# Layer-0 front end: three-deep buffering of the transposed hidden rows, new places for the staging tiles and PSUM banks, and more filler matmuls on the tensor engine

A Trainium2 kernel in raw Bass, reviewed for correctness before it was run.

## The reference

~~~python
import numpy as np
import jax
import jax.numpy as jnp
def _softmax(x, axis=-1):
    return jax.nn.softmax(x, axis=axis)
def _gelu(x):
    return jax.nn.gelu(x, approximate=True)
def _silu(x):
    return jax.nn.silu(x)
def _sigmoid(x):
    return jax.nn.sigmoid(x)
def _layernorm(x, axis=-1, eps=1e-05):
    m = jnp.mean(x, axis=axis, keepdims=True)
    v = jnp.var(x, axis=axis, keepdims=True)
    return (x - m) / jnp.sqrt(v + eps)
def _scatter_add(tgt, idx, src, axis=0):
    return tgt.at[idx].add(src)
def _segment_sum(src, seg, n):
    return jax.ops.segment_sum(src, seg, n)
kernel_name = 'mk_adj_preln_d4_adj_r2_de0d44'
def setup_inputs(seed: int=0):
    np.random.seed(seed)
    _w = jnp.asarray
    def _rec_inputs():
        import jax
        import jax.numpy as jnp
        _gk = jax.random.key(seed)
        x = -0.0002928 + 1 * jax.random.normal(jax.random.fold_in(_gk, 1), (2048, 256), jnp.float32)
        _w = (1.0 + jnp.arange(2048, dtype=jnp.float32)) ** (-0.5)
        _w = _w / _w.mean()
        _pij = jnp.clip(0.000976562 * _w[:, None] * _w[None, :], 0.0, 1.0)
        _a = jax.random.uniform(jax.random.fold_in(_gk, 2), (2048, 2048)) < _pij
        _a = jnp.logical_or(_a, jnp.eye(2048, dtype=bool))
        _af = _a.astype(jnp.float32)
        _af = _af * jax.random.uniform(jax.random.fold_in(_gk, 3), (2048, 2048), jnp.float32, 0.05, 1)
        adj = _af
        return (x, adj)
    x, adj = _rec_inputs()
    def _L0_gnn_setup():
        import jax, jax.numpy as jnp
        import numpy as np
        IN_F = 256
        OUT_F = 256
        N = 4096
        key = jax.random.key(seed)
        k1, k2, k3 = jax.random.split(key, 3)
        x = jax.random.normal(k1, (N, IN_F), dtype=jnp.float32)
        graph = jax.random.uniform(k2, (N, N), dtype=jnp.float32)
        std = float(np.sqrt(2.0 / (IN_F + OUT_F)))
        weight = jax.random.normal(k3, (IN_F, OUT_F), dtype=jnp.float32) * std
        bias = jnp.zeros((OUT_F,), dtype=jnp.float32)
        return {'x': x, 'graph': graph, 'weight': weight, 'bias': bias}
    _L0_gnn_all = _L0_gnn_setup()
    _L0_gnn_in = {k: v for k, v in _L0_gnn_all.items() if k in ('weight', 'bias')}
    del _L0_gnn_all
    def _L1_gnn_setup():
        import jax, jax.numpy as jnp
        import numpy as np
        N = 4096
        D = 256
        EPS = 1e-12
        key = jax.random.key(seed)
        k1, k2 = jax.random.split(key)
        cur = jax.random.normal(k1, (N, D), dtype=jnp.float32)
        incidence_m = jax.random.normal(k2, (N, N), dtype=jnp.float32)
        return {'cur': cur, 'incidence_m': incidence_m}
    _L1_gnn_all = _L1_gnn_setup()
    _L1_gnn_in = {k: v for k, v in _L1_gnn_all.items() if k in ()}
    del _L1_gnn_all
    def _L2_gnn_setup():
        import jax, jax.numpy as jnp
        import numpy as np
        N_HEADS = 4
        N_HIDDEN = 256
        SLOPE = 0.01
        NEG = -1000000000.0
        key = jax.random.key(seed)
        k1, k2, k3, k4 = jax.random.split(key, 4)
        N, F_IN = (4096, 256)
        h = jax.random.normal(k1, (N, F_IN), dtype=jnp.float32)
        W = jax.random.normal(k2, (F_IN, N_HIDDEN * N_HEADS), dtype=jnp.float32) * 0.05
        a = jax.random.normal(k3, (N_HEADS, 2 * N_HIDDEN, 1), dtype=jnp.float32) * 0.05
        adj_mat = jnp.where(jax.random.uniform(k4, (N, N)) < 0.01, 0.0, NEG).astype(jnp.float32)
        return {'h': h, 'adj_mat': adj_mat, 'W': W, 'a': a}
    _L2_gnn_all = _L2_gnn_setup()
    _L2_gnn_in = {k: v for k, v in _L2_gnn_all.items() if k in ('W', 'a')}
    del _L2_gnn_all
    def _L3_gnn_setup():
        import jax, jax.numpy as jnp
        import numpy as np
        def _bin_sign(v):
            return jnp.sign(v)
        def _bin_sign_z(v):
            return jnp.maximum(jnp.sign(v), 0.0)
        key = jax.random.key(seed)
        k1, k2, k3 = jax.random.split(key, 3)
        N, D_IN, D_OUT = (4096, 256, 256)
        x = jax.random.normal(k1, (N, D_IN), dtype=jnp.float32)
        support = jax.random.uniform(k2, (N, N), dtype=jnp.float32)
        weight = jax.random.normal(k3, (D_OUT, D_IN), dtype=jnp.float32)
        return {'x': x, 'support': support, 'weight': weight}
    _L3_gnn_all = _L3_gnn_setup()
    _L3_gnn_in = {k: v for k, v in _L3_gnn_all.items() if k in ('weight',)}
    del _L3_gnn_all
    return {'x': x, 'adj': adj, 'L0_gnn_weight': _L0_gnn_in['weight'], 'L0_gnn_bias': _L0_gnn_in['bias'], 'L2_gnn_W': _L2_gnn_in['W'], 'L2_gnn_a': _L2_gnn_in['a'], 'L3_gnn_weight': _L3_gnn_in['weight']}
def reference(x, adj, L0_gnn_weight, L0_gnn_bias, L2_gnn_W, L2_gnn_a, L3_gnn_weight):
    import jax
    import jax.numpy as jnp
    def _L0_gnn_ref(x, graph, weight, bias):
        import jax, jax.numpy as jnp
        import numpy as np
        IN_F = 256
        OUT_F = 256
        N = 4096
        gt = graph.T
        deg = jnp.sum(gt, axis=1)
        d_inv_sqrt = deg ** (-0.5)
        norm = d_inv_sqrt[:, None] * gt * d_inv_sqrt[None, :]
        h = x @ weight
        y = norm @ h + bias
        return y
    def _L1_gnn_ref(cur, incidence_m):
        import jax, jax.numpy as jnp
        import numpy as np
        N = 4096
        D = 256
        EPS = 1e-12
        mask = incidence_m > 0
        head = jax.lax.stop_gradient(mask.astype(incidence_m.dtype))
        head = head / jnp.maximum(jnp.sqrt(jnp.sum(head * head, axis=-1, keepdims=True)), EPS)
        inc = incidence_m + head
        edge_fea = inc @ cur
        edge_degree = jnp.sum(inc, axis=-1, keepdims=True)
        return edge_fea / edge_degree
    def _L2_gnn_ref(h, adj_mat, W, a):
        import jax, jax.numpy as jnp
        import numpy as np
        N_HEADS = 4
        N_HIDDEN = 256
        SLOPE = 0.01
        NEG = -1000000000.0
        N = h.shape[0]
        ht = (h @ W).reshape(N, N_HEADS, N_HIDDEN).transpose(1, 0, 2)
        a_src = a[:, :N_HIDDEN, 0]
        a_dst = a[:, N_HIDDEN:, 0]
        src = jnp.einsum('hnd,hd->hn', ht, a_src)
        dst = jnp.einsum('hnd,hd->hn', ht, a_dst)
        e = jax.nn.leaky_relu(src[:, :, None] + dst[:, None, :], SLOPE) + adj_mat[None]
        att = jax.nn.softmax(e, axis=-1)
        h_prime = jnp.einsum('hij,hjd->hid', att, ht)
        return h_prime.mean(axis=0)
    def _L3_gnn_ref(x, support, weight):
        import jax, jax.numpy as jnp
        import numpy as np
        def _bin_sign(v):
            return jnp.sign(v)
        def _bin_sign_z(v):
            return jnp.maximum(jnp.sign(v), 0.0)
        bw = _bin_sign(weight)
        ba = _bin_sign_z(x)
        xw = ba @ bw.T
        out = support @ xw
        return jax.nn.relu(out)
    h = jnp.maximum(_layernorm(x, axis=-1), 0.0)
    x = x + _L0_gnn_ref(h, adj, L0_gnn_weight, L0_gnn_bias)
    h = jnp.maximum(_layernorm(x, axis=-1), 0.0)
    x = x + _L1_gnn_ref(h, adj)
    h = jnp.maximum(_layernorm(x, axis=-1), 0.0)
    x = x + _L2_gnn_ref(h, adj, L2_gnn_W, L2_gnn_a)
    h = jnp.maximum(_layernorm(x, axis=-1), 0.0)
    x = x + _L3_gnn_ref(h, adj, L3_gnn_weight)
    return x
_drawn_inputs = setup_inputs
def setup_inputs(seed=0):
    import zlib
    import numpy as np
    out = dict(_drawn_inputs(seed))
    spreads = {'L0_gnn_bias': (0.0, 0.1)}
    factors = {}
    for name, (base, spread) in spreads.items():
        noise = np.random.default_rng([zlib.crc32(name.encode()), seed]).standard_normal(out[name].shape)
        drawn = base * np.exp(spread * noise) if base else spread * noise
        out[name] = jnp.asarray(drawn.astype(out[name].dtype))
    for name, factor in factors.items():
        out[name] = (out[name] * factor).astype(out[name].dtype)
    return out
~~~

## The kernel before

This version passed the check below.

Parts that the change does not touch are left out, as marked.

~~~python
from contextlib import ExitStack
import concourse.bass as bass
from concourse import mybir
F32 = mybir.dt.float32
F16 = mybir.dt.float16
ALU = mybir.AluOpType
ACT = mybir.ActivationFunctionType
AX_X = mybir.AxisListType.X
RMAX = bass.bass_isa.ReduceOp.max
P = 128
KB = 1024
ADJ_SCALE = 256.0
H_SCALE = 16.0
W_SCALE = 16.0
P_SCALE = 4096.0
LN_EPS = 1e-5
NORM_EPS = 1e-12
SLOPE = 0.01
def gnn_stack(nc, x_d, adj_d, w0_d, b0_d, w2_d, a2_d, w3_d, out_d):
    N, D = x_d.shape
    NB = N // P
    DC = D // P
    HEADS = a2_d.shape[0]
    HD = HEADS * D
    DE = D + 1
    DS = D + 2
    QB = 4
    NQ = NB // QB
    HALF = N // 2
    HBK = NB // 2
    TG = 4
    SLOTS = 6
    HALVES = 2 * NB
    XP = NB // 4
# ... lines 35 to 37 left out
    at_dram = nc.dram_tensor("adj_t_parts", (NB, P, 2 * N), F16, kind="Internal").ap()
    e_dram = nc.dram_tensor("exp_adj_t", (NB, NB, P, P), F32, kind="Internal").ap()
    u_dram = nc.dram_tensor("u_rows", (NB, HEADS, P), F32, kind="Internal").ap()
    with ExitStack() as ctx:
        def sb(name, shape, dt):
            return ctx.enter_context(nc.sbuf_tensor(name, shape, dt))
        def sem(name):
            return ctx.enter_context(nc.semaphore(name))
        x = sb("x", [P, NB, D], F32)
        ident = sb("ident", [P, P], F32)
        ident16 = sb("ident16", [P, P], F16)
        ones16 = sb("ones16", [P, P], F16)
        row_pair = sb("row_pair", [P, 2, D], F32)
        bias = row_pair[:, 0, :]
# ... lines 52 to 73 left out
        up_i = sb("up_i", [P, NB, HEADS], F32)
        neg_mean = sb("neg_mean", [P, QB], F32)
        inv_l = sb("inv_l", [P, 2, QB], F32)
        ARENA = 184 * KB + 512
        arena = sb("arena", [P, ARENA // 4], F32)
        def view(off, shape, dt):
            size = 4 if dt == F32 else 2
            n = 1
            for s in shape:
                n *= s
            words = (n * size + 3) // 4
            v = arena[:, off // 4:off // 4 + words]
            if dt == F16:
                v = v.bitcast(F16)
            if len(shape) == 1:
                return v
            names = " ".join("abcd"[:len(shape)])
            return v.rearrange(f"p ({names}) -> p {names}", **{"abcd"[k]: s for k, s in enumerate(shape)})
        nat = view(0, [NB, 2, NB, P], F16)
        G0 = 128 * KB
        g_hi = view(G0, [NB, D], F16)
        g_lo = view(G0 + 8 * KB, [NB, D], F16)
        w0_f = view(G0, [DC, D], F32)
        w0_hi = view(G0 + 2 * KB, [DC, D], F16)
        w0_lo = view(G0 + 3 * KB, [DC, D], F16)
        w3_f = view(G0 + 4 * KB, [DC, D], F32)
        w3_s = view(G0 + 6 * KB, [DC, D], F16)
        hrelu = view(G0 + 8 * KB, [2, D], F32)
        h0_t = view(G0 + 10 * KB, [2, 2 * DC, P], F16)
        H1 = 144 * KB
        hw = view(H1, [NB, D], F32)
        h1_hi = view(H1, [NB, DS], F16)
        h1_lo = view(H1 + NB * DS * 2, [NB, D], F16)
        STG = 162 * KB
        stage = view(STG, [4, HALF], F32)
        slots = [view(STG + 4 * KB * k, [HALF], F32) for k in range(5)] + [view(G0 + 12 * KB, [HALF], F32)]
        LN = 178 * KB
        ln_relu = view(LN, [2, D], F32)
        nat_max = view(LN + 2 * KB, [N], F16)
        HT = HEADS * NB * DS * 2
        H2T = 2 * HT + 48 * KB
        at = view(0, [2, 2, NB, P], F16)
        mask = view(16 * KB, [2, NB, P], F16)
        e_out = view(24 * KB, [2, NB, P], F32)
        w2_f = view(56 * KB, [DC, HD], F32)
        a_bc = view(64 * KB, [HEADS * 2 * D], F32)
        wa_junk = view(LN + 2 * KB, [D], F32)
        h2_hi = view(74 * KB, [2, D], F16)
        h2_lo = view(75 * KB, [2, D], F16)
        h2_t = view(H2T, [2 * DC, N], F16)
        w2_hi = view(H2T + 16 * KB, [DC, HD], F16)
        w2_lo = view(H2T + 20 * KB, [DC, HD], F16)
        ht_hi = view(0, [HEADS, NB, DS], F16)
        ht_lo = view(HT, [HEADS, NB, DS], F16)
        PR = 2 * HT
        prob = view(PR, [4, QB * P], F32)
        p_hi = view(PR + 8 * KB, [4, QB * P], F16)
        p_lo = view(PR + 12 * KB, [4, QB * P], F16)
        U = PR + 16 * KB
        u_bc = view(U, [HEADS, N], F32)
        RING3 = U + 32 * KB
        at3 = view(RING3, [4, 2, NB, P], F16)
        ba_loop = view(RING3 + 24 * KB, [QB, D], F16)
        bat_loop = view(RING3 + 26 * KB, [2, 2 * DC, P], F16)
        ba_tail = view(RING3 + 40 * KB, [QB, D], F16)
        bat_tail = view(RING3 + 42 * KB, [2, 2 * DC, P], F16)
        head_out = view(RING3 + 28 * KB, [QB, D], F32)
        xw = view(RING3 + 32 * KB, [NB, D], F16)
        up_t = view(RING3 + 32 * KB, [P], F32)
        e_in = view(RING3 + 40 * KB, [NB, QB * P], F32)
        EARLY = 4
        DINV_PIECES = ((0, 1), (1, 4), (4, 9), (9, NB))
        def row_slot(t):
            return 2 + (4 * t) // 3
        ps = ctx.enter_context(nc.psum_tensor("ps", [P, 8, 512], F32))
        def ps16(bank):
            return ps[:, bank, :].bitcast(F16)
        x_in = [sem(f"x_in{p}") for p in range(4)]
        w0_in = sem("w0_in")
        w3_in = sem("w3_in")
        w2_in = sem("w2_in")
        consts = sem("consts")
        ident_zero = sem("ident_zero")
        slot_in = [sem(f"slot_in{k}") for k in range(SLOTS)]
        half_in = [sem(f"half_in{k}") for k in range(4)]
        nat_hi_done = sem("nat_hi_done")
        nat_lo_done = sem("nat_lo_done")
        deg_done = sem("deg_done")
        max_made = sem("max_made")
        ht_ones = sem("ht_ones")
        sum4 = sem("sum4")
        dv = sem("dv")
        stats_done = sem("stats_done")
        rstd_done = sem("rstd_done")
        w3_signed = sem("w3_signed")
        w3_t_ps = sem("w3_t_ps")
        w3_t_done = sem("w3_t_done")
        w0_hi_done = sem("w0_hi_done")
        w0_lo_done = sem("w0_lo_done")
        relu0 = sem("relu0")
        h0_hi_done = sem("h0_hi_done")
        h0_lo_done = sem("h0_lo_done")
        h0_t_ps = sem("h0_t_ps")
        hw_ps = sem("hw_ps")
        hw_done = sem("hw_done")
        shift_done = sem("shift_done")
# ... lines 180 to 253 left out
        def _(sp):
# ... lines 255 to 270 left out
            def load_pass2(i, b, first):
                for s in range(2):
                    k = 2 * b + s
                    if first:
                        sp.wait_ge(nat_lo_done, HALVES)
                    else:
                        sp.wait_ge(t_ps, 2 * (4 * (i - 1) + k) + 2)
# ... lines 278 to 340 left out
        def _(pool):
            nc.gpsimd.memset(ident[:, :], 0.0).then_inc(ident_zero, 1)
            nc.gpsimd.memset(ones16[:, :], 1.0).then_inc(consts, 1)
            nc.gpsimd.memset(neg_half[:, :], -0.5).then_inc(consts, 1)
            pool.wait_ge(ident_zero, 1)
# ... lines 346 to 375 left out
            pool.wait_ge(dmax_part, 1)
            nc.gpsimd.partition_all_reduce(dmax[:, 1, :], dmax[:, 0, :], P, RMAX).then_inc(dmax_all, 1)
            for group in range(NQ * HEADS - 1):
                q = group // HEADS
                pool.wait_ge(head_scaled, (group + 1) * QB)
                nc.gpsimd.dma_start(x[:, QB * q:QB * (q + 1), :], head_out[:, :, :], accum_op=ALU.add
                                    ).then_inc(head_added, 16)
        @block.tensor
        def _(pe):
            mm = nc.tensor.matmul
            pe.wait_ge(consts, 4)
            def turn_w3():
                pe.wait_ge(w3_signed, 1)
                for c in range(DC):
                    for oc in range(DC):
                        ins = nc.tensor.transpose(ps16(5)[:, (c * DC + oc) * P:(c * DC + oc + 1) * P],
                                                  w3_s[:, oc, c * P:(c + 1) * P], ident16[:, :])
                ins.then_inc(w3_t_ps, 1)
            def degrees(n):
                j, s = n // 2, n % 2
                pe.wait_ge(nat_lo_done, n + 1)
                for a in range(s * HBK, (s + 1) * HBK):
                    for part in range(2):
                        ins = mm(ps[:, 4, a:a + 1], nat[:, a, part, j, :], ones16[:, 0:1], start=False,
                                 stop=(j == NB - 1 and part == 1), skip_group_check=True)
                return ins
            def h0_transposes(t):
                b = t % 2
                pe.wait_ge(relu0, t + 1)
                if t >= 2:
                    pe.wait_ge(h0_lo_done, t - 1)
                for c in range(DC):
                    ins = nc.tensor.transpose(ps[:, b, c * P:(c + 1) * P], hrelu[:, b, c * P:(c + 1) * P],
                                              ident[:, :])
                ins.then_inc(h0_t_ps, 1)
            def h0_products(t):
                b = t % 2
                pe.wait_ge(h0_lo_done, t + 1)
                if t == 0:
                    pe.wait_ge(w0_lo_done, 1)
                if t >= 2:
                    pe.wait_ge(hw_done, t - 1)
                n = 0
                for ha, wb in ((0, w0_hi), (0, w0_lo), (1, w0_hi)):
                    for c in range(DC):
                        ins = mm(ps[:, 2 + b, 0:D], h0_t[:, b, ha * DC + c, :], wb[:, c, :],
                                 start=(n == 0), stop=(n == 5))
                        n += 1
                ins.then_inc(hw_ps, 1)
            mm(ps[:, 4, 0:NB], ones16[:, :], zero16[:, :], start=True, stop=False, skip_group_check=True)
            def unread(count):
                for k in range(count):
                    mm(ps[:, 6, :], ones16[:, :], nat[:, 0, 0, 0:4, :], start=True, stop=True)
            for n in range(HALVES):
                for t in range(NB):
                    if row_slot(t) + 3 == n:
                        h0_products(t)
                    if row_slot(t) == n:
                        h0_transposes(t)
                ins = degrees(n)
                if n == SLOTS + 12:
                    turn_w3()
                if HALVES - 5 <= n < HALVES - 1:
                    unread(3)
            ins.then_inc(deg_done, 1)
            unread(6)
            def layer0(i, first, only=(0, 1)):
                for b in only:
                    ib = 2 * i + b
                    if not first:
                        pe.wait_ge(y_taken, 2 * i + b - 1)
                    for j in range(NB):
                        mm(ps[:, 2 + b, 0:D], nat[:, ib, 0, j, :], g_hi[:, j, :], start=(j == 0), stop=False)
                        mm(ps[:, 2 + b, 0:D], nat[:, ib, 0, j, :], g_lo[:, j, :], start=False, stop=False)
                        ins = mm(ps[:, 2 + b, 0:D], nat[:, ib, 1, j, :], g_hi[:, j, :], start=False,
                                 stop=(j == NB - 1))
                    ins.then_inc(y_ps, 1)
            for j in range(NB):
                pe.wait_ge(g_lo_done, j + 1)
                s, e = (j == 0), (j == NB - 1)
                for b in range(2):
                    mm(ps[:, 2 + b, 0:D], nat[:, b, 0, j, :], g_hi[:, j, :], start=s, stop=False)
                    mm(ps[:, 2 + b, 0:D], nat[:, b, 0, j, :], g_lo[:, j, :], start=False, stop=False)
                    ins = mm(ps[:, 2 + b, 0:D], nat[:, b, 1, j, :], g_hi[:, j, :], start=False, stop=e)
                    if e:
                        ins.then_inc(y_ps, 1)
            with nc.tensor.Fori(1, NB // 2 - 1) as i:
                layer0(i, False)
            def transpose_group(i, b, g, first):
                if g % 2 == 0:
                    k = 2 * b + g // 2
# ... lines 467 to 471 left out
                for a in range(TG):
                    jb = TG * g + a
                    ins = nc.tensor.transpose(ps[:, 4 + g % 2, a * P:(a + 1) * P],
                                              stage[:, 2 * b + g // 2, (jb % HBK) * P:(jb % HBK + 1) * P],
                                              ident[:, :])
                ins.then_inc(t_ps, 1)
            def products1(i, b, g, first):
# ... lines 479 to 482 left out
                for a in range(TG):
# ... lines 484 to 490 left out
                    s, e = (j == 0), (j == NB - 1)
                    mm(ps[:, 2 * b, 0:DE], at[:, b, 0, j, :], h1_hi[:, j, 0:DE], start=s, stop=False)
                    mm(ps[:, 2 * b, 0:D], at[:, b, 0, j, :], h1_lo[:, j, :], start=False, stop=False)
                    mm(ps[:, 2 * b, 0:DE], at[:, b, 1, j, :], h1_hi[:, j, 0:DE], start=False, stop=e)
                    mm(ps[:, 2 * b + 1, 0:D], mask[:, b, j, :], h1_lo[:, j, :], start=s, stop=False,
                       skip_group_check=True)
                    ins = mm(ps[:, 2 * b + 1, 0:DE], mask[:, b, j, :], h1_hi[:, j, 0:DE], start=False, stop=e,
                             skip_group_check=True)
                return ins
            def h2_transposes(t, b):
                pe.wait_ge(h2_hi_done, t + 1)
                pe.wait_ge(h2_lo_done, t + 1)
                for part, src in enumerate((h2_hi, h2_lo)):
                    for c in range(DC):
                        ins = nc.tensor.transpose(ps16(6)[:, (part * DC + c) * P:(part * DC + c + 1) * P],
                                                  src[:, b, c * P:(c + 1) * P], ident16[:, :])
                ins.then_inc(h2_t_ps, 1)
            def scores(t):
                pe.wait_ge(h2_t_done, t + 1)
                n = 0
                for ha, wb in ((0, wa_hi), (0, wa_lo), (1, wa_hi)):
                    for c in range(DC):
                        ins = mm(ps[:, 7, bass.ds(t * (2 * HEADS), 2 * HEADS)],
                                 h2_t[:, ha * DC + c, bass.ds(t * P, P)], wb[:, c, :], start=(n == 0),
                                 stop=(n == 5), skip_group_check=True)
                        n += 1
                ins.then_inc(sd_ps, 1)
# ... lines 518 to 562 left out
            nc.tensor.transpose(ps[0:HEADS * NB, 4, 0:P], up_i[:, :, :].rearrange("p t h -> p (t h)"),
                                ident[:, :]).then_inc(ut_ps, 1)
            with nc.tensor.Fori(1, NB // 2) as i:
                ht_block(i, False)
            def head_products(q, head, first):
                b = head % 2
                group = q * HEADS + head
                for j in range(NB):
# ... lines 571 to 581 left out
                    for r in range(QB):
# ... lines 583 to 586 left out
                        lo = p_lo[:, slot, r * P:(r + 1) * P]
                        mm(ps[:, bank, 0:DE], hi, ht_hi[:, head, j, 0:DE], start=s, stop=False)
                        mm(ps[:, bank, 0:DE], hi, ht_lo[:, head, j, 0:DE], start=False, stop=False)
                        ins = mm(ps[:, bank, 0:DE], lo, ht_hi[:, head, j, 0:DE], start=False, stop=e)
                    ins.then_inc(p_used, 1)
                    if not first and head == 2:
# ... lines 593 to 598 left out
            def binary_turn(q, pair, bank, ba):
                pe.wait_ge(ba_done, QB * q + 2 * pair + 2)
                for k in range(2 * DC):
                    ins = nc.tensor.transpose(ps16(bank)[:, k * P:(k + 1) * P],
                                              ba[:, 2 * pair + k // DC, (k % DC) * P:(k % DC + 1) * P],
                                              ident16[:, :])
                ins.then_inc(ba_t_ps, 1)
            def binary_product(q, pair, bank, bat):
                pe.wait_ge(ba_t_done, 2 * q + pair + 1)
                for k in range(2 * DC):
                    ins = mm(ps[:, bank, (k // DC) * D:(k // DC + 1) * D], bat[:, pair, k, :],
                             bw_t[:, k % DC, :], start=(k % DC == 0), stop=(k % DC == DC - 1))
                ins.then_inc(xw_ps, 1)
# ... lines 612 to 616 left out
            def layer3_products(k, blocks):
                for j in blocks:
                    mm(ps[:, k, 0:D], at3[:, k, 0, j, :], xw[:, j, :], start=(j == 0), stop=False)
                    ins = mm(ps[:, k, 0:D], at3[:, k, 1, j, :], xw[:, j, :], start=False, stop=(j == NB - 1))
                return ins
            pe.wait_ge(xw_done, 2 * (NQ - 1))
# ... lines 623 to 631 left out
            pe.wait_ge(xw_done, 2 * NQ)
            for k in range(4):
                layer3_products(k, range(NB - QB, NB)).then_inc(o_ps, 1)
            with nc.tensor.Fori(1, NB // 4) as i:
                for k in range(4):
                    pe.wait_ge(at3_in[k], 16 * (i + 1))
                    pe.wait_ge(o_done, 4 * (i - 1) + k + 1)
                    layer3_products(k, range(NB)).then_inc(o_ps, 1)
        @block.scalar
        def _(act):
            copy = ACT.Copy
            def adj_high(n):
                j, s = n // 2, n % 2
                act.wait_ge(slot_in[n % SLOTS], 16 * (n // SLOTS + 1))
                nc.scalar.activation(nat[:, s * HBK:(s + 1) * HBK, 0, j, :],
                                     slots[n % SLOTS].rearrange("p (a n) -> p a n", a=HBK), copy,
                                     scale=ADJ_SCALE).then_inc(nat_hi_done, 1)
            def h0_relu(t):
                if t % XP == 0:
                    act.wait_ge(shift_done, t // XP + 1)
                    act.wait_ge(rstd_done, t // XP + 1)
                if t >= 2:
                    act.wait_ge(h0_t_ps, t - 1)
                nc.scalar.activation(hrelu[:, t % 2, :], x[:, t, :], ACT.Relu, bias=neg_shift[:, t:t + 1],
                                     scale=rstd[:, t:t + 1]).then_inc(relu0, 1)
            def h0_high(t):
                act.wait_ge(h0_t_ps, t + 1)
                if t >= 2:
                    act.wait_ge(hw_ps, t - 1)
                nc.scalar.activation(h0_t[:, t % 2, 0:DC, :].rearrange("p a n -> p (a n)"),
                                     ps[:, t % 2, 0:D], copy).then_inc(h0_hi_done, 1)
            def hw_copy(t):
                act.wait_ge(hw_ps, t + 1)
                nc.scalar.activation(hw[:, t, :], ps[:, 2 + t % 2, 0:D], copy,
                                     scale=1.0 / (H_SCALE * W_SCALE)).then_inc(hw_done, 1)
            for n in range(HALVES):
                adj_high(n)
                if n == 2:
                    act.wait_ge(w0_in, 16)
                    nc.scalar.activation(w0_hi, w0_f, copy, scale=W_SCALE).then_inc(w0_hi_done, 1)
                for t in range(NB):
                    if row_slot(t) + 5 == n:
                        hw_copy(t)
                    if row_slot(t) + 1 == n:
                        h0_high(t)
                    if row_slot(t) - 1 == n:
                        h0_relu(t)
                if n == SLOTS + 14:
                    act.wait_ge(w3_t_ps, 1)
                    nc.scalar.activation(bw_t[:, :, :].rearrange("p c d -> p (c d)"), ps16(5)[:, 0:DC * D], copy
                                         ).then_inc(w3_t_done, 1)
            act.wait_ge(hw_done, NB)
            act.wait_ge(hw_ps, NB)
            for t in range(NB):
                for piece, (lo, hi) in enumerate(DINV_PIECES):
                    if t == lo:
                        act.wait_ge(dinv_done, piece + 1)
                nc.scalar.activation(g_hi[:, t, :], hw[:, t, :], copy,
                                     scale=dinv_in[:, t:t + 1]).then_inc(g_hi_done, 1)
            def h1_high(i, b):
                act.wait_ge(relu1, 2 * i + b + 1)
                act.wait_ge(rs1, 2 * i + b + 1)
                nc.scalar.activation(h1_hi[:, 2 * i + b, 0:D], ln_relu[:, b, :], copy,
                                     scale=rstd[:, bass.ds(2 * i + b, 1)]).then_inc(h1_hi_done, 1)
            with nc.scalar.Fori(0, NB // 2 - 1) as i:
                for b in range(2):
                    h1_high(i, b)
            def adj_t_group(i, b, g, first):
# ... lines 700 to 705 left out
                nc.scalar.activation(at[:, b, 0, TG * g:TG * g + TG, :].rearrange("p j n -> p (j n)"),
                                     ps[:, 4 + g % 2, :], copy, scale=ADJ_SCALE).then_inc(at_hi_done, 1)
                nc.scalar.activation(e_out[:, b, TG * g:TG * g + TG, :].rearrange("p j n -> p (j n)"),
                                     ps[:, 4 + g % 2, :], ACT.Exp, bias=amax[:, 2:3]).then_inc(e_done, 1)
            def h2_high(t, b):
                act.wait_ge(relu2, t + 1)
                act.wait_ge(rs2, t + 1)
                nc.scalar.activation(h2_hi[:, b, :], ln_relu[:, b, :], copy,
                                     scale=row_n[:, b, 7:8]).then_inc(h2_hi_done, 1)
            def h2_turned(t):
                act.wait_ge(h2_t_ps, t + 1)
                nc.scalar.activation(h2_t[:, :, bass.ds(t * P, P)],
                                     ps16(6)[:, 0:2 * DC * P].rearrange("p (a n) -> p a n", a=2 * DC), copy
                                     ).then_inc(h2_t_done, 1)
            act.wait_ge(amax_neg, 1)
            act.wait_ge(y_ps, NB - 3)
            for b in range(2):
                for g in (2 * b, 2 * b + 1):
                    adj_t_group(0, 0, g, True)
                h1_high(NB // 2 - 1, b)
            for g in range(NB // TG):
                adj_t_group(0, 1, g, True)
            act.wait_ge(w2_in, 32)
            act.wait_ge(y_ps, NB)
            nc.scalar.activation(w2_hi, w2_f, copy, scale=W_SCALE).then_inc(w2_hi_done, 1)
            def layer1(i):
                for b in range(2):
# ... lines 733 to 765 left out
            act.wait_ge(ut_ps, 1)
            nc.scalar.activation(up_t[0:HEADS * NB, :], ps[0:HEADS * NB, 4, 0:P], copy).then_inc(ut_done, 1)
            with nc.scalar.Fori(1, NB // 2 - 2) as i:
                ht_high(i)
            for pair in range(2):
                for j in (2 * pair, 2 * pair + 1):
                    act.wait_ge(p_done, j + 1)
                    nc.scalar.activation(p_hi[:, j, :], prob[:, j, :], copy).then_inc(p_hi_done, 1)
                ht_high(NB // 2 - 2 + pair)
            def scale_head(group, b, r):
# ... lines 776 to 783 left out
            def binary_input(part, q, r, ba):
                t = QB * q + r
                n = 3 * t
                if part == 1:
                    if q < NQ - 1:
                        act.wait_ge(head_added, 16 * (q + 1) * HEADS)
                    else:
                        act.wait_ge(head_scaled, NQ * HEADS * QB - QB + r + 1)
                    nc.scalar.activation(ba[:, r, :], x[:, t, :], copy, scale=-1.0 / D,
                                         accum_out=neg_mean[:, r:r + 1]).then_inc(ba_chain, 1)
                elif part == 2:
# ... lines 795 to 802 left out
            def binary_turned(q, pair, bat, bank=0):
                act.wait_ge(ba_t_ps, 2 * q + pair + 1)
                nc.scalar.activation(bat[:, pair, :, :].rearrange("p k n -> p (k n)"),
                                     ps16(bank + pair)[:, 0:2 * DC * P], copy).then_inc(ba_t_done, 1)
            def binary_out(q, pair, bank=2):
                act.wait_ge(xw_ps, 2 * q + pair + 1)
                nc.scalar.activation(xw[:, QB * q + 2 * pair:QB * q + 2 * pair + 2, :].rearrange("p t d -> p (t d)"),
                                     ps[:, bank + pair, :], copy, scale=1.0 / ADJ_SCALE).then_inc(xw_done, 1)
            def head_high(q, hp, b, first, norms=False, turns=False):
                head = 2 * hp + b
                group = q * HEADS + head
                for j in range(EARLY if first else 0, NB):
                    step = group * NB + j
                    act.wait_ge(p_done, step + 1)
                    if not (first and j < 4):
                        act.wait_ge(p_used, step - 3)
                    nc.scalar.activation(p_hi[:, j % 4, :], prob[:, j % 4, :], copy).then_inc(p_hi_done, 1)
                    if not first and 4 <= j < 4 + QB:
                        scale_head(group - 1, 1 - b, j - 4)
# ... lines 822 to 845 left out
        def _(dve):
# ... lines 847 to 854 left out
            def sign_w3():
                dve.wait_ge(w3_in, 32)
                link(v.tensor_scalar(w3_s, w3_f, 0.0, None, ALU.is_lt))
                v.scalar_tensor_tensor(w3_s, w3_f, 0.0, w3_s, ALU.is_gt, ALU.subtract).then_inc(w3_signed, 1)
            def x_stats(p):
                dve.wait_ge(x_in[p], 16)
                for t in range(XP * p, XP * p + XP):
                    ins = v.bn_stats(stats[:, t, :], x[:, t, :])
                link(ins)
                for t in range(XP * p, XP * p + XP):
                    ins = v.bn_aggr(mean_var[:, t, :], stats[:, t, :])
                link(ins)
                v.tensor_scalar(var_eps[:, XP * p:XP * p + XP], mean_var[:, XP * p:XP * p + XP, 1], LN_EPS,
                                H_SCALE ** -2, ALU.add, ALU.mult).then_inc(stats_done, 1)
            def x_shift(p):
                dve.wait_ge(rstd_done, p + 1)
                v.scalar_tensor_tensor(neg_shift[:, XP * p:XP * p + XP], mean_var[:, XP * p:XP * p + XP, 0], -1.0,
                                       rstd[:, XP * p:XP * p + XP], ALU.mult, ALU.mult).then_inc(shift_done, 1)
            def adj_low(n):
                j, s = n // 2, n % 2
                dve.wait_ge(nat_hi_done, n + 1)
                v.scalar_tensor_tensor(nat[:, s * HBK:(s + 1) * HBK, 1, j, :],
                                       slots[n % SLOTS].rearrange("p (a n) -> p a n", a=HBK), ADJ_SCALE,
                                       nat[:, s * HBK:(s + 1) * HBK, 0, j, :], ALU.mult, ALU.subtract
                                       ).then_inc(nat_lo_done, 1)
            def h0_low(t):
                dve.wait_ge(h0_hi_done, t + 1)
                v.tensor_tensor(h0_t[:, t % 2, DC:2 * DC, :].rearrange("p a n -> p (a n)"), ps[:, t % 2, 0:D],
                                h0_t[:, t % 2, 0:DC, :].rearrange("p a n -> p (a n)"), ALU.subtract
                                ).then_inc(h0_lo_done, 1)
            for p in range(4):
                x_stats(p)
            for n in range(HALVES):
                adj_low(n)
                if n in (0, 1):
                    x_shift(2 * n)
                    x_shift(2 * n + 1)
                if n == 4:
                    dve.wait_ge(w0_hi_done, 1)
                    v.scalar_tensor_tensor(w0_lo, w0_f, W_SCALE, w0_hi, ALU.mult, ALU.subtract
                                           ).then_inc(w0_lo_done, 1)
                if n == SLOTS + 11:
                    sign_w3()
                for t in range(NB):
                    if row_slot(t) + 2 == n:
                        h0_low(t)
            dve.wait_ge(deg_done, 1)
            v.tensor_scalar(deg[:, :], ps[:, 4, 0:NB], 2.0 ** -16, None, ALU.mult).then_inc(deg_copied, 1)
            dve.wait_ge(hw_done, NB)
            for t in range(NB):
                dve.wait_ge(g_hi_done, t + 1)
                v.scalar_tensor_tensor(g_lo[:, t, :], hw[:, t, :], dinv_in[:, t:t + 1], g_hi[:, t, :],
                                       ALU.mult, ALU.subtract).then_inc(g_lo_done, 1)
            dve.wait_ge(dinv_done, len(DINV_PIECES))
            v.tensor_scalar(dinv_out[:, :], dinv_in[:, :], 2.0 ** -16, None, ALU.mult).then_inc(dinv_scaled, 1)
            dve.wait_ge(dinv_scaled, 1)
# ... lines 911 to 914 left out
            def h1_low(t, b):
                dve.wait_ge(h1_hi_done, t + 1)
                v.scalar_tensor_tensor(h1_lo[:, t, :], ln_relu[:, b, :], rstd[:, bass.ds(t, 1)],
                                       h1_hi[:, t, 0:D], ALU.mult, ALU.subtract).then_inc(h1_lo_done, 1)
            def layer0(t, b, maxima, first=False):
                if maxima:
                    for m in range(2):
                        dve.wait_ge(max_made, 2 * t + m + 1)
                        v.tensor_tensor(nat_max, nat_max,
                                        nat[:, 2 * t + m, 0, :, :].rearrange("p a n -> p (a n)"), ALU.max
                                        ).then_inc(max_made, 1)
                v.tensor_tensor(x[:, t, :], x[:, t, :], bias, ALU.add).then_inc(dl, 1)
# ... lines 927 to 939 left out
                v.tensor_scalar(var_eps[:, bass.ds(t, 1)], mean_var[:, b, 1:2], LN_EPS, H_SCALE ** -2,
                                ALU.add, ALU.mult).then_inc(ve1, 1)
                v.tensor_scalar(ln_relu[:, b, :], x[:, t, :], mean_var[:, b, 0:1], 0.0, ALU.subtract,
                                ALU.max).then_inc(relu1, 1)
            def w2_a(c, heads):
                for h in heads:
                    for side in range(2):
                        k = side * HEADS + h
                        link(v.tensor_tensor_reduce(wa_junk, w2_f[:, c, h * D:(h + 1) * D],
                                                    a_bc[:, (2 * h + side) * D:(2 * h + side + 1) * D],
                                                    W_SCALE, 0.0, ALU.mult, ALU.add, wa[:, c, k:k + 1]))
            layer0(0, 0, True, True)
            layer0(1, 1, True)
            with nc.vector.Fori(1, NB // 4) as i:
                for b in range(2):
                    layer0(2 * i + b, b, True)
            dve.wait_ge(max_made, NB + 1)
            v.tensor_reduce(amax[:, 0:1], nat_max, AX_X, ALU.max).then_inc(amax_part, 1)
# ... lines 958 to 964 left out
            link(v.tensor_copy(wa_hi[:, :, :], wa[:, :, :]))
            v.tensor_tensor(wa_lo[:, :, :], wa[:, :, :], wa_hi[:, :, :], ALU.subtract).then_inc(wa_done, 1)
            dve.wait_ge(amax_all, 1)
            v.tensor_scalar(amax[:, 2:3], amax[:, 1:2], -1.0 / ADJ_SCALE, None, ALU.mult).then_inc(amax_neg, 1)
            def adj_t_group(i, b, g):
                n = 4 * (2 * i + b) + g
                dve.wait_ge(e_done, n + 1)
                v.scalar_tensor_tensor(at[:, b, 1, TG * g:TG * g + TG, :].rearrange("p j n -> p (j n)"),
                                       ps[:, 4 + g % 2, :], ADJ_SCALE,
                                       at[:, b, 0, TG * g:TG * g + TG, :].rearrange("p j n -> p (j n)"),
                                       ALU.mult, ALU.subtract).then_inc(at_lo_done, 1)
                v.tensor_scalar(mask[:, b, TG * g:TG * g + TG, :].rearrange("p j n -> p (j n)"),
                                ps[:, 4 + g % 2, :], 0.0, None, ALU.is_gt).then_inc(mask_done, 1)
# ... lines 978 to 1017 left out
            def h2_low(t, b):
                dve.wait_ge(h2_hi_done, t + 1)
                v.scalar_tensor_tensor(h2_lo[:, b, :], ln_relu[:, b, :], row_n[:, b, 7:8], h2_hi[:, b, :],
                                       ALU.mult, ALU.subtract).then_inc(h2_lo_done, 1)
            def layer1(i, b, low):
                steps = (row_counts, row_sums, row_norm, h2_low)
# ... lines 1024 to 1030 left out
            dve.wait_ge(w2_hi_done, 1)
            v.scalar_tensor_tensor(w2_lo, w2_f, W_SCALE, w2_hi, ALU.mult, ALU.subtract).then_inc(w2_lo_done, 1)
            with nc.vector.Fori(1, NB // 2) as i:
                for b in range(2):
# ... lines 1035 to 1046 left out
            dmax_bc = dmax[:, 1:2, :].broadcast_to([P, NB, HEADS])
            v.tensor_tensor(w_j[:, :, :], sd[:, :, HEADS:2 * HEADS], dmax_bc, ALU.subtract).then_inc(d_shift, 1)
            link(v.tensor_tensor(up_i[:, :, :], sd[:, :, 0:HEADS], dmax_bc, ALU.add))
            v.tensor_scalar(up_i[:, :, :], up_i[:, :, :], 0.0, None, ALU.max).then_inc(up_arg, 1)
# ... lines 1051 to 1058 left out
            v.scalar_tensor_tensor(ht_lo[:, :, :, D], vp_cols, H_SCALE * W_SCALE, ht_hi[:, :, :, D],
                                   ALU.mult, ALU.subtract).then_inc(ht_ones, 1)
            def numerators(q, h, j, step):
                if h == 0 and j % TG == 0:
# ... lines 1063 to 1069 left out
            def ht_low(i):
                for b in range(2):
                    for h in range(HEADS):
# ... lines 1073 to 1075 left out
                        v.scalar_tensor_tensor(ht_lo[:, h, 2 * i + b, 0:D],
                                               ps[:, 2 * b + h // 2, (h % 2) * D:(h % 2 + 1) * D],
                                               vp_j[:, 2 * i + b, h:h + 1], ht_hi[:, h, 2 * i + b, 0:D],
                                               ALU.mult, ALU.subtract).then_inc(ht_lo_done, 1)
            with nc.vector.Fori(0, NB // 2 - 2) as i:
                ht_low(i)
# ... lines 1082 to 1122 left out
_INS = ["x", "adj", "L0_gnn_weight", "L0_gnn_bias", "L2_gnn_W", "L2_gnn_a", "L3_gnn_weight"]
_OUT = ((2048, 256), "float32")
def kernel(**inputs):
# ... lines 1126 to 1131 left out
    for name in _INS:
        a = _np.ascontiguousarray(inputs[name])
        arrays[f"in_{name}_dram"] = a
        args.append(nc.dram_tensor(f"in_{name}_dram", a.shape, _mybir.dt.from_np(a.dtype),
                                   kind="ExternalInput").ap())
    args.append(nc.dram_tensor("out_dram", _OUT[0], _mybir.dt.from_np(_np.dtype(_OUT[1])),
# ... lines 1138 to 1142 left out
~~~

## The change

The first phase interleaves degree sums over the adjacency with the transposes and products of the normalised input rows. The change gives the transposed rows three PSUM banks and three SBUF buffers instead of two, so that the transpose of one row block waits on the block three back. The relu staging tile moves to a free 2 KB of the arena to make room. Discarded matmuls now run at the start and after most degree steps, to keep the tensor engine's clock up, and they write bank 7 because bank 6 holds transposes.

~~~diff
--- before.py
+++ after.py
@@ -97,10 +97,10 @@
         w0_hi = view(G0 + 2 * KB, [DC, D], F16)
         w0_lo = view(G0 + 3 * KB, [DC, D], F16)
         w3_f = view(G0 + 4 * KB, [DC, D], F32)
         w3_s = view(G0 + 6 * KB, [DC, D], F16)
-        hrelu = view(G0 + 8 * KB, [2, D], F32)
-        h0_t = view(G0 + 10 * KB, [2, 2 * DC, P], F16)
+        hrelu = view(160 * KB, [2, D], F32)
+        h0_t = view(G0 + 8 * KB, [3, 2 * DC, P], F16)
         H1 = 144 * KB
         hw = view(H1, [NB, D], F32)
         h1_hi = view(H1, [NB, DS], F16)
         h1_lo = view(H1 + NB * DS * 2, [NB, D], F16)
@@ -141,8 +141,9 @@
         xw = view(RING3 + 32 * KB, [NB, D], F16)
         up_t = view(RING3 + 32 * KB, [P], F32)
         e_in = view(RING3 + 40 * KB, [NB, QB * P], F32)
         EARLY = 4
+        H0_BANK = (0, 1, 6)
         DINV_PIECES = ((0, 1), (1, 4), (4, 9), (9, NB))
         def row_slot(t):
             return 2 + (4 * t) // 3
         ps = ctx.enter_context(nc.psum_tensor("ps", [P, 8, 512], F32))
@@ -399,14 +400,14 @@
                         ins = mm(ps[:, 4, a:a + 1], nat[:, a, part, j, :], ones16[:, 0:1], start=False,
                                  stop=(j == NB - 1 and part == 1), skip_group_check=True)
                 return ins
             def h0_transposes(t):
-                b = t % 2
                 pe.wait_ge(relu0, t + 1)
-                if t >= 2:
-                    pe.wait_ge(h0_lo_done, t - 1)
+                if t >= 3:
+                    pe.wait_ge(h0_lo_done, t - 2)
                 for c in range(DC):
-                    ins = nc.tensor.transpose(ps[:, b, c * P:(c + 1) * P], hrelu[:, b, c * P:(c + 1) * P],
+                    ins = nc.tensor.transpose(ps[:, H0_BANK[t % 3], c * P:(c + 1) * P],
+                                              hrelu[:, t % 2, c * P:(c + 1) * P],
                                               ident[:, :])
                 ins.then_inc(h0_t_ps, 1)
             def h0_products(t):
                 b = t % 2
@@ -417,16 +418,19 @@
                     pe.wait_ge(hw_done, t - 1)
                 n = 0
                 for ha, wb in ((0, w0_hi), (0, w0_lo), (1, w0_hi)):
                     for c in range(DC):
-                        ins = mm(ps[:, 2 + b, 0:D], h0_t[:, b, ha * DC + c, :], wb[:, c, :],
+                        ins = mm(ps[:, 2 + b, 0:D], h0_t[:, t % 3, ha * DC + c, :], wb[:, c, :],
                                  start=(n == 0), stop=(n == 5))
                         n += 1
                 ins.then_inc(hw_ps, 1)
+            for k in range(50):
+                mm(ps[:, 7, 0:P], ones16[:, :], ones16[:, :], start=True, stop=True)
             mm(ps[:, 4, 0:NB], ones16[:, :], zero16[:, :], start=True, stop=False, skip_group_check=True)
             def unread(count):
                 for k in range(count):
-                    mm(ps[:, 6, :], ones16[:, :], nat[:, 0, 0, 0:4, :], start=True, stop=True)
+                    mm(ps[:, 7, :].rearrange("p (a n) -> p a n", a=4), ones16[:, :], nat[:, 0:4, 0, 0, :],
+                       start=True, stop=True)
             for n in range(HALVES):
                 for t in range(NB):
                     if row_slot(t) + 3 == n:
                         h0_products(t)
@@ -434,10 +438,10 @@
                         h0_transposes(t)
                 ins = degrees(n)
                 if n == SLOTS + 12:
                     turn_w3()
-                if HALVES - 5 <= n < HALVES - 1:
-                    unread(3)
+                if 2 <= n < HALVES - 1:
+                    unread(2)
             ins.then_inc(deg_done, 1)
             unread(6)
             def layer0(i, first, only=(0, 1)):
                 for b in only:
@@ -655,12 +659,12 @@
                 nc.scalar.activation(hrelu[:, t % 2, :], x[:, t, :], ACT.Relu, bias=neg_shift[:, t:t + 1],
                                      scale=rstd[:, t:t + 1]).then_inc(relu0, 1)
             def h0_high(t):
                 act.wait_ge(h0_t_ps, t + 1)
-                if t >= 2:
-                    act.wait_ge(hw_ps, t - 1)
-                nc.scalar.activation(h0_t[:, t % 2, 0:DC, :].rearrange("p a n -> p (a n)"),
-                                     ps[:, t % 2, 0:D], copy).then_inc(h0_hi_done, 1)
+                if t >= 3:
+                    act.wait_ge(hw_ps, t - 2)
+                nc.scalar.activation(h0_t[:, t % 3, 0:DC, :].rearrange("p a n -> p (a n)"),
+                                     ps[:, H0_BANK[t % 3], 0:D], copy).then_inc(h0_hi_done, 1)
             def hw_copy(t):
                 act.wait_ge(hw_ps, t + 1)
                 nc.scalar.activation(hw[:, t, :], ps[:, 2 + t % 2, 0:D], copy,
                                      scale=1.0 / (H_SCALE * W_SCALE)).then_inc(hw_done, 1)
@@ -878,10 +882,11 @@
                                        nat[:, s * HBK:(s + 1) * HBK, 0, j, :], ALU.mult, ALU.subtract
                                        ).then_inc(nat_lo_done, 1)
             def h0_low(t):
                 dve.wait_ge(h0_hi_done, t + 1)
-                v.tensor_tensor(h0_t[:, t % 2, DC:2 * DC, :].rearrange("p a n -> p (a n)"), ps[:, t % 2, 0:D],
-                                h0_t[:, t % 2, 0:DC, :].rearrange("p a n -> p (a n)"), ALU.subtract
+                v.tensor_tensor(h0_t[:, t % 3, DC:2 * DC, :].rearrange("p a n -> p (a n)"),
+                                ps[:, H0_BANK[t % 3], 0:D],
+                                h0_t[:, t % 3, 0:DC, :].rearrange("p a n -> p (a n)"), ALU.subtract
                                 ).then_inc(h0_lo_done, 1)
             for p in range(4):
                 x_stats(p)
             for n in range(HALVES):
~~~

## The check

The check is the build for the chip, then a run in the instruction-level simulator with its race detector on. The run must end, and the outputs must be finite and agree with the reference within bounds. The ways it can end:

A. it passes
B. a data race: two accesses to the same memory (SBUF, PSUM or DRAM) that nothing orders, a PSUM bank conflict among them
C. a semaphore race: a wait that different increments can meet, or an increment or clear that is not ordered with a wait and can change what the wait sees
D. deadlock or hang: instructions wait on each other for ever, whether the build finds the cycle, the simulator stops, or the run times out
E. NaN or inf turns up in an output or on the way
F. wrong values: finite, but they differ from the reference by more than the check allows
G. a read of memory that was never written or still holds another tile's data, or an access out of bounds
H. the build refuses the kernel: no space, an operand or instruction that the hardware rules do not allow, or a check of the builder such as low-precision accumulation
I. the chip stops the program with an error

## The review, before the run

**Arena.** `hw` ends at 144+16 = 160 KB and `slots[0]` starts at 162 KB. `hrelu` at 160 KB is 2·256·4 = 2 KB and fits exactly. The new `h0_t` is 3·4·128·2 = 3 KB, at G0+8 to G0+11 KB. It lies above `w3_s` (ends G0+7 KB) and below `slots[5]` (G0+12 KB).

Two of the later tiles that overlap these:
- `h1_lo` starts 8256 bytes into H1 and ends at 160 KB+64, so its last 64 bytes fall on `hrelu`.
- `g_lo` covers `h0_t`.

DVE writes both only after `dve.wait_ge(hw_done, NB)`. That count follows `hw_ps` 16, hence every transpose and product. Safe.

**Transpose banks 0, 1, 6.** `h0_transposes(t)` waits `h0_lo_done >= t - 2`, so `h0_low(t-3)` is done. That is the last reader of the bank, and it waited for ACT's read through `h0_hi_done`. For t = 3 the wait is 1, and block 0 used bank 0. Blocks 0 to 2 need no wait. Bank 6 no longer has another user in this phase; `h2_transposes` takes it much later.

**`h0_t` buffers.** `h0_high(t)` waits `hw_ps >= t - 2`, so `h0_products(t-3)` has read the same buffer. That product had waited for `h0_low(t-3)`, so DVE's read and write are covered too. `h0_low(t)` follows `h0_hi_done` t+1 and inherits this order. All four users index `t % 3`.

**`hrelu`.** It is still two deep. Writer `h0_relu(t)` waits `h0_t_ps >= t - 1`, so transpose t-2 has read it. The reader uses `hrelu[:, t % 2, ...]`. Consistent.

**Banks 2 and 3.** `h0_products` keeps `2 + b` and `hw_done >= t - 1`. Unchanged, and `b` is still defined there.

**Deadlock.** The order on each engine is unchanged apart from matmuls without waits. Every edited wait asks for a smaller count than before. No new cycle can form. No semaphore gains or loses an increment.

**Filler operands.** `unread` now reads `nat[:, 0:4, 0, 0, :]`. `adj_high(0)` writes blocks 0 to 7 of part 0, j = 0, which covers it. The first call is at n = 2, after `nat_lo_done >= 3`. The old slice (j = 0 to 3 of block 0) would not have been ready so early. The 50 opening matmuls read `ones16` after `pe.wait_ge(consts, 4)`, as the existing bank-4 matmul does.

Later overlays of these bytes (`at`, `mask`, `e_out`) begin after ACT's `y_ps` wait of NB-3. PE reaches that count after `unread(6)`.

**Filler output, bank 7.** Every write is `start=True, stop=True`, and no visible ACT or DVE code reads bank 7 in this phase. The next visible user is `scores`, on the same engine and with its own start flag. The open degree group is in bank 4, whose bits a start in bank 7 does not clear; the Trainium skill's "PSUM — Partial Sum Buffer" limits the clear to the output's own bank.

**Operand form.** The output view is [128, 4, 128], 512 fp32, exactly one bank. The moving side has the same shape with an outer step of 4096 elements. The earlier version already accepted a moving operand written with three dimensions, though a contiguous one; the outer step of 4096 is new.

**`deg_done`.** At n = 31 the guard `2 <= n < HALVES - 1` is false, and `unread` has its own scope. `ins` is therefore still the last degree matmul.

**Numerics.** The fillers are never read, and the real arithmetic is the same with other addresses.

**Least trust.** Bank 7 deserves it: an omitted later call to `unread`, or an omitted early use of bank 7, would now collide with it. The tensor-engine code of this phase is shown in full and has neither. The shown layer-0 code on ACT and DVE reads banks 0 to 6 only.

Chances: A 92%, B 3%, C 0.5%, D 0.5%, E 0.5%, F 1.5%, G 0.5%, H 1%, I 0.5%.
Forecast: A.

## The result

The version passed the check. It also gave the right result on a Trainium2 chip.

## An earlier try

An earlier version of this change read memory that it had not written, or went out of bounds:

~~~text
RuntimeError: Attempt to read data for sbuf tensor arena (id: 36) accessed memory that's partially uninitialized
~~~

From that version to this one:

~~~diff
--- before.py
+++ after.py
@@ -422,19 +422,20 @@
                         ins = mm(ps[:, 2 + b, 0:D], h0_t[:, t % 3, ha * DC + c, :], wb[:, c, :],
                                  start=(n == 0), stop=(n == 5))
                         n += 1
                 ins.then_inc(hw_ps, 1)
             for k in range(50):
                 mm(ps[:, 7, 0:P], ones16[:, :], ones16[:, :], start=True, stop=True)
             mm(ps[:, 4, 0:NB], ones16[:, :], zero16[:, :], start=True, stop=False, skip_group_check=True)
             def unread(count):
                 for k in range(count):
-                    mm(ps[:, 7, :], ones16[:, :], nat[:, 0, 0, 0:4, :], start=True, stop=True)
+                    mm(ps[:, 7, :].rearrange("p (a n) -> p a n", a=4), ones16[:, :], nat[:, 0:4, 0, 0, :],
+                       start=True, stop=True)
             for n in range(HALVES):
                 for t in range(NB):
                     if row_slot(t) + 3 == n:
                         h0_products(t)
                     if row_slot(t) == n:
                         h0_transposes(t)
                 ins = degrees(n)
                 if n == SLOTS + 12:
                     turn_w3()
~~~

## Which parts matter

Each of these was run through the same check:

- the change without its part at lines 425 to 428 (from `mm(ps[:, 4, 0:NB], ones16[:, :], zero16[:, :], start=True, stop=False,`) of the kernel before: read memory that it had not written, or went out of bounds ("RuntimeError: Attempt to read data for sbuf tensor arena (id: 36) accessed memory that's partially uninitialized")
- the change without its part at lines 659 to 883 (from `if t >= 2:`) of the kernel before: failed with a data race ("PsumBankConflict: PSUM bank conflict (core 0): DVE READ(ps) and the earlier PE WRITE(ps) both use PSUM bank 0, partitions 0-31, and nothing orders them: the earlier instruction is PE instruction #175 and engine DVE is only synchronized with PE instructions through #149. Two engines may not access one 2048-byte PSUM bank within the same 32-partition quadrant at the same time, reads included and whether or not their bytes overlap (here partitions 0-127 on PE and 0-127 on DVE): the bank is one single-ported RAM per partition and the hardware does not arbitr")

## Why

**Three banks.** `H0_BANK = (0, 1, 6)` gives block t the bank `H0_BANK[t % 3]`. Before reusing one, PE waits `pe.wait_ge(h0_lo_done, t - 2)`, so `h0_low(t-3)` has finished. That DVE step itself waited on `h0_hi_done`, so ACT's read of the bank is also over. Block 3 returns to bank 0 after a wait for 1, which is the count left by block 0.

The order needs PE, ACT and DVE to change index together. The run without the ACT and DVE part shows the slip: PE rotates three banks while the readers still use `t % 2`. Count PE's matmuls and transposes from 1:
- The opening gives 50 + 1 = 51.
- Degree steps 0 and 1 bring it to 83.
- Steps 2, 3 and 4 add 2 transposes, 16 degree matmuls and 2 fillers each, reaching 143.
- Step 5 starts with `h0_products(0)`, numbers 144 to 149, and ends at 167.
- Step 6 starts with `h0_products(1)`, up to 173, then `h0_transposes(3)`, numbers 174 and 175.

Both numbers in the message fit. With the old `h0_high(2)` waiting `hw_ps` 1, DVE's `h0_low(2)` is ordered after #149 and no later. It then reads bank 0, and nothing orders that read against block 3's transpose, #175, which writes the bank. In the accepted version `h0_low(2)` reads bank 6, which block 5 reuses only after `h0_lo_done` reaches 3.

**`h0_t` buffers.** The ACT wait `act.wait_ge(hw_ps, t - 2)` makes product t-3 finish before its buffer is overwritten. Writers and reader all use `t % 3`. Rotating the index at only some of these sites would break this; no run here tests the product's index alone.

**Filler input.** `adj_high(n)` fills blocks `s * HBK` to `(s + 1) * HBK` of one `j = n // 2`. The first `unread(2)` runs at n = 2, after `degrees(2)` has waited for `nat_lo_done` 3. By then the halves for n = 0, 1 and 2 are guaranteed. The slice `nat[:, 0:4, 0, 0, :]` needs only n = 0.

The old slice `nat[:, 0, 0, 0:4, :]` also needs j = 2 and 3 of block 0, hence n = 4 and n = 6. It was sound when fillers began at `HALVES - 5` = 27. The earlier try kept it with the early fillers and stopped on "partially uninitialized", as did the run that restored this part.

**Filler output.** Bank 6 now holds transposes, so the fillers write `ps[:, 7, :]`, which no shown code reads in this phase. The degree group stays open in bank 4. A start flag clears bits only in its own bank, as the Trainium skill's "PSUM — Partial Sum Buffer" states. Fillers left in bank 6 would be unordered with ACT and DVE reads of every third block. That is not run alone: the run that restored the old `unread` stopped on its input first.

**Arena.** `hrelu` is 2 KB at 160 KB, between `hw` (ends at 160 KB) and `slots[0]` (162 KB). A third `hrelu` buffer would not have fitted in that gap; not run. `h0_t` takes G0+8 to G0+11 KB, below the slot at G0+12 KB. `g_lo` and the last 64 bytes of `h1_lo` overlay these tiles, but only after `dve.wait_ge(hw_done, NB)`, which follows every transpose and product.

**Not settled.** The runs do not separate the arena move, the bank-7 choice or the 50 opening matmuls. No timing is shown, so whether the fillers help speed is open.

## On a chip

The version also gave the right result on a Trainium2 chip, so correctness there rests on that run. The fillers' effect on speed rests on nothing shown; the Trainium skill's "TensorE: Matmul & The Clock Gate" says the array's clock follows recent activity in a free-running window, so it would have to be measured on the chip.

## The review in hindsight

The forecast was right, and two steps decided it. One matched each transpose bank with its last reader: "`h0_transposes(t)` waits `h0_lo_done >= t - 2`, so `h0_low(t-3)` is done", together with, for the `h0_t` buffers, "All four users index `t % 3`". The run without the ACT and DVE part failed at block 2, the first block where PE's index and the readers' index differ.

The other step asked when the filler's input is written: "The old slice (j = 0 to 3 of block 0) would not have been ready so early." The earlier try failed with that slice. The review gave n = 2 for the first `unread` call but left out the number that makes it firm: j = 3 of block 0 arrives with n = 6.

Least trust went to bank 7, as a dependence on omitted code. No run tested that choice alone. The two places that the runs show to be fragile were both checked and closed by lines of code.

## What to carry to other kernels

When a buffer goes from two deep to three, list every engine that indexes it, change the index in all of them, and recheck each wait that guards reuse; one left on the old modulus can meet the writer in a bank with nothing to order the two. When a discarded matmul (not a transpose) is moved earlier, its operands must still be initialised: find the loop step that writes the last byte it reads and compare that with what the waits before its first issue guarantee. An access that was safe near the end of a fill loop may be unwritten near its start, and a slice along what the first step fills can replace it.
